# A change to a kernel

A Trainium2 kernel in raw Bass. Each change is traced through the code before it is run; then its result is given, and at the end why.

## The inputs

From the reference program:

~~~python
kernel_name = 'mk_gnn_preln_d4_gnn_r32_9aa2c1'
~~~

The reference program's inputs, by name, type and shape:

~~~text
x: float32 [3125, 256]
src: int32 [50000]
dst: int32 [50000]
edge_attr_5: float32 [50000, 5]
edge_weight: float32 [50000]
L0_gnn_edge_rep: float32 [6250, 256]
L0_gnn_W1: float32 [512, 256]
L0_gnn_g1: float32 [256]
L0_gnn_b1: float32 [256]
L0_gnn_W2a: float32 [256, 512]
L0_gnn_g2a: float32 [512]
L0_gnn_b2a: float32 [512]
L0_gnn_W2b: float32 [512, 256]
L0_gnn_g2b: float32 [256]
L0_gnn_b2b: float32 [256]
L0_gnn_epsilon: float32 []
L1_gnn_lin0_w: float32 [256, 256]
L1_gnn_lin0_b: float32 [256]
L1_gnn_conv_w: float32 [3, 256, 256]
L2_gnn_weight: float32 [256, 256]
L2_gnn_attn_l: float32 [4, 64]
L2_gnn_attn_r: float32 [4, 64]
L3_gnn_W1: float32 [256, 256]
L3_gnn_b1: float32 [256]
L3_gnn_W2: float32 [256, 256]
L3_gnn_b2: float32 [256]
L3_gnn_wa1: float32 [256]
L3_gnn_ba1: float32 [1]
L3_gnn_wa2: float32 [256]
L3_gnn_ba2: float32 [1]
~~~

## The kernel

This version passes the check below. Parts that the changes do not touch are left out, as marked.

~~~python
from contextlib import ExitStack
import concourse.bass as bass
from concourse import mybir
ALU = mybir.AluOpType
ACT = mybir.ActivationFunctionType
F32 = mybir.dt.float32
F32R = mybir.dt.float32r
I32 = mybir.dt.int32
AX_X = mybir.AxisListType.X
P = 128
N = 3125
E = 50000
H = 256
NT = -(-N // P)
NP = NT * P
LAST = N - (NT - 1) * P
BLK = 448
NB = -(-N // BLK)
LD = NB * BLK
JH = H // P
HALF = 7
# ... lines 22 to 29 left out
SPARE = NP * LD
MROWS = ITER * P
assert MROWS >= NP + P
ZW = NP * LD // (ITER * P)
assert ZW * ITER * P == NP * LD and ZW <= LD
COPIES = 3
HEADS = 4
OC = H // HEADS
XW = H + 2 * HEADS
GROUPS = ((0, 4), (4, 3))
UW = 2 * BLK
RING = 6
ROWS = 4
ALPHA = 0.9
# ... lines 44 to 54 stand in the diff
def chain_per(c):
    return len([j for j in range(2 * HALF) if j % COPIES == c])
def chain_before(i, j):
    return chain_per(j % COPIES) * i + j // COPIES
# ... lines 59 to 62 left out
        self.sem, self.n, self.extra = sem, 0, 0
# ... lines 64 to 71 left out
def loop(eng, count, body, signals=()):
# ... lines 73 to 79 left out
    for s in signals:
        assert s.n == start[s] + 2 * per[s]
# ... lines 82 to 85 left out
    return range(b0 + 2 * h, min(b0 + nb, b0 + 2 * h + 2))
def unit_keys(gi, h):
    return [(GROUPS[gi][0], j, b) for j in range(JH) for b in unit_blocks(gi, h)]
# ... lines 89 to 95 stand in the diff
    def add(stage, keys, who):
        plan.extend((stage, k, who) for k in keys)
    add("hT", tg, "V")
    add("P", pairs, "A")
    add("erT", tg, "V")
    add("Q", pairs, "A")
    add("mean", [(0,), (1,)], "V")
    add("agg0", dense, "V")
    add("h2", [(j, b) for j in range(2 * JH) for b in range(NB)], "A")
    add("h3", [(j, b) for j in range(JH) for b in range(NB)], "A")
    add("back0", pairs, "V")
    add("gT1", tg, "V")
    add("x0", [(j, b) for j in range(JH) for b in range(NB)], "A")
    add("x0n", pairs, "V")
    add("dinv", [(g,) for g in range(-(-NT // 4))], "V")
    for li in range(3):
        add(f"agg1{li}", dense, "V")
        add(f"cv{li}", pairs, "V")
    add("gT2", tg, "V")
    add("xt", [(t,) for t in range(NT)], "A")
    add("gT3", tg, "V")
    add("xi", [(j, b) for j in range(JH) for b in range(NB)], "A")
    add("a1", [(b,) for b in range(NB)], "A")
    add("xj", pairs, "V")
    add("agg3", dense, "V")
    add("back3", pairs, "V")
    return plan
def gnn_kernel(nc, x, src, dst, edge_weight, edge_rep, W1, g1, b1, W2a, g2a, b2a, W2b, g2b, b2b,
# ... lines 124 to 126 left out
    number = {(s, k): g for g, (s, k, _) in enumerate(plan)}
    nth, seen = [], {"A": 0, "V": 0}
    for _, _, who in plan:
        seen[who] += 1
        nth.append(seen[who])
    with ExitStack() as ctx:
        def sb(name, shape, dt=F32):
            return ctx.enter_context(nc.sbuf_tensor(name, shape, dt))
        def sem(name):
            return ctx.enter_context(nc.semaphore(name))
# ... lines 137 to 139 left out
        tab_p = nc.dram_tensor("tab_p", (NP, H), F32).ap()
        tab_q = nc.dram_tensor("tab_q", (NP, H), F32).ap()
        zbuf = nc.dram_tensor("zbuf", (P, CH, H), F32).ap()
        msum = [nc.dram_tensor(f"msum{c}", (MROWS, H), F32).ap() for c in range(COPIES)]
        tab_x = nc.dram_tensor("tab_x", (NP, XW), F32).ap()
        tab_l = nc.dram_tensor("tab_l", (NP, HEADS), F32).ap()
        counts_rows = counts[0:SPARE].rearrange("(r c) o -> r (c o)", c=LD)
        weights_rows = weights[0:SPARE].rearrange("(r c) o -> r (c o)", c=LD)
        W_ = NT * H
# ... lines 149 to 152 left out
        def view(at, *dims):
            n = 1
            for d in dims:
                n *= d
            v = reg[:, at:at + n]
            if len(dims) == 1:
                return v
            if len(dims) == 2:
                return v.rearrange("p (a b) -> p a b", a=dims[0])
            return v.rearrange("p (a b c) -> p a b c", a=dims[0], b=dims[1])
        RA, RB, RC, RD, RE, RF = (k * W_ for k in range(6))
        x_nat = view(RA, NT, H)
        g_nat = view(RB, NT, H)
        gT = view(RC, JH, NP)
# ... lines 167 to 171 left out
        gp = view(at, 2 * HALF, H); at += 2 * HALF * H
# ... lines 173 to 208 left out
        xj_tmp, oT = view(RD, NT, H), view(RC, JH, NP)
# ... lines 210 to 213 left out
        dinv_end = w2a_flat[:, 0:BLK]
        out_pair = [w2a_flat[:, BLK:BLK + 2 * H].rearrange("p (t c) -> p t c", c=H), w2b[:, 2:4, :]]
        lin0 = sb("lin0", [P, JH, H])
        conv = sb("conv", [P, 3 * JH, H])
        gatw = sb("gatw", [P, JH, XW])
        w31 = sb("w31", [P, JH, H])
        w32 = sb("w32", [P, JH, H])
        attn = w1[:, 0:2, :]
        attn_tmp = w1[:, 2:4, :]
# ... lines 223 to 245 left out
        stats = sb("stats", [P, 28, 6])
# ... lines 247 to 253 left out
        el = sb("el", [P, NT, HEADS])
        al = sb("al", [P, NT, HEADS])
        am = sb("am", [P, 2, NT])
        ps = [ctx.enter_context(nc.psum_tensor(f"ps{k}", [P, 512], F32)) for k in range(8)]
# ... lines 258 to 271 left out
        filled, drained_v, drained_a = sem("filled"), sem("drained_v"), sem("drained_a")
        drained = {"V": drained_v, "A": drained_a}
# ... lines 274 to 282 left out
        bn_var, bn_std, edge_bn, deg_var, deg_std = (
            sem("bn_var"), sem("bn_std"), sem("edge_bn"), sem("deg_var"), sem("deg_std"))
        z_loaded = [sem(f"z_loaded{h}") for h in range(2)]
# ... lines 286 to 292 stand in the diff
        lhs_in, lhs_high, lhs_low = sem("lhs_in"), sem("lhs_high"), sem("lhs_low")
        bnn_var, bnn_std, bnn_scale, bnn_relu = sem("bnn_var"), sem("bnn_std"), sem("bnn_scale"), sem("bnn_relu")
        sup_tail = sem("sup_tail")
        gat_w_ready, xt_stored, gi_ready, gat_loaded, edge_l, edge_x = (
# ... lines 297 to 304 stand in the diff
        def bcast(v, n):
            return v.unsqueeze(2).to_broadcast([v.shape[0], v.shape[1], n])
        def empty_bank(eng, g, also=()):
# ... lines 308 to 311 left out
        passes = ["agg0", "agg10", "agg11", "agg12", "agg3"]
# ... lines 313 to 316 left out
        def unit_width(q):
            return len(unit_blocks(unit(q)[1], q % 2)) * BLK
# ... lines 319 to 324 left out
        lhs_r = {at: rounded(f"lhs_r{at // W_}", at, W_) for at in sorted({at for pair in lhs_at for at in pair})}
        rows_r = {at: rounded(f"rows_r{k}", at, UW) for k, at in enumerate(sorted({at for pair in rows_at for at in pair}))}
        def lhs_split(pi, part):
            return lhs_r[lhs_at[pi][part]][:, :].rearrange("p (t c) -> p t c", c=H)
# ... lines 329 to 332 left out
        def lhs_step(pi, s):
            return {0: 0, 2: NSPLIT, 3: NSPLIT + NPAIR, 4: NSPLIT + 2 * NPAIR}[pi] + s + 1
# ... lines 335 to 349 left out
        def low_rows(q):
# ... lines 351 to 356 left out
            else:
                nc.vector.scalar_tensor_tensor(low, rows, dinv[:, t:t + 1], high, ALU.mult,
# ... lines 359 to 367 left out
        def _(sp):
            sp.wait_ge(memset_done, 1)
            for dst_t, dram, s in ((x_nat, x, x_loaded), (er_nat, edge_rep[0:N], er_loaded)):
                sp.dma_start(dst_t[:, 0:NT - 1, :], nat(dram)).then_inc(s, 16)
# ... lines 372 to 382 left out
            for tab in (tab_p, tab_q):
                sp.dma_start(tab[N:NP], zeros[0:NP - N, 0:H]).then_inc(tables_stored, 16)
            for k, (tab, nat_t) in enumerate(((tab_p, p_nat), (tab_q, g_nat))):
                sp.wait_ge(centred, k + 1)
                sp.dma_start(nat(tab), nat_t[:, 0:NT - 1, :]).then_inc(tables_stored, 16)
# ... lines 388 to 390 left out
            sp.dma_start(g1row, g1.unsqueeze(0).to_broadcast([P, H])).then_inc(late_rows, 16)
            sp.dma_start(b1row, b1.unsqueeze(0).to_broadcast([P, H])).then_inc(late_rows, 16)
# ... lines 393 to 395 left out
            sp.dma_start(gatw[:, :, 0:H], gat_w.rearrange("(j p) n -> p j n", p=P)).then_inc(w_loaded, 16)
# ... lines 397 to 407 left out
            def store_z(i):
                for h in range(2):
                    n = 2 * i + h
                    for k in (1, 3):
# ... lines 412 to 415 left out
                        if piece < COPIES:
                            sp.dma_start(msum[piece][bass.ds(P * i, P)], zeros[:, 0:H]).then_inc(zeroed_w, 16)
# ... lines 418 to 430 left out
                                 zbuf[:, bass.ds(HALF * n, HALF), :]).then_inc(z_loaded[h], 16)
            loop(sp, ITER, load_z)
            for c in range(COPIES):
# ... lines 434 to 441 stand in the diff
                    _, gi, t, h = unit(q)
                    c0 = unit_blocks(gi, h)[0] * BLK
                    if q == 0:
# ... lines 445 to 453 left out
            for pi in range(4):
                stream(pi)
                if pi == 0:
                    sp.wait_ge(filled, number["Q", (12,)] + 1)
                    sp.dma_start(attn[:, 0, :], attn_l.rearrange("h d -> (h d)").unsqueeze(0).to_broadcast([P, H])).then_inc(gat_loaded, 16)
                    sp.dma_start(attn[:, 1, :], attn_r.rearrange("h d -> (h d)").unsqueeze(0).to_broadcast([P, H])).then_inc(gat_loaded, 16)
            sp.wait_ge(drained_a, nth[number["xt", (NT - 1,)]])
            sp.dma_start(tab_x.rearrange("(t p) c -> p t c", p=P), xt_nat).then_inc(xt_stored, 16)
            sp.dma_start(tab_l.rearrange("(t p) c -> p t c", p=P), xt_nat[:, :, H:H + HEADS]).then_inc(xt_stored, 16)
            sp.wait_ge(filled, number["h3", (JH - 1, NB - 1)] + 1)
# ... lines 464 to 474 stand in the diff
            pool.memset(ones[:, :], 1.0).then_inc(consts_ready, 1)
            pool.wait_ge(consts_ready, 2)
# ... lines 477 to 483 left out
            pool.iota(rank[:, 2:3], [[0, 1]], base=NP, channel_multiplier=1, allow_small_or_imprecise_dtypes=True).then_inc(consts_ready, 1)
# ... lines 485 to 512 left out
            def add_weights(o, w):
                wait(pool, weight_added, 16 * w)
                pool.sem_inc(pool_go, 1)
                pool.indirect_dma_start(
                    weights, bass.IndirectOffsetOnAxis(ap=w_ix[:, o:o + 1], axis=0),
                    w_vals[:, o:o + 1], None, compute_op=ALU.add,
                ).then_inc(weight_added, 16)
            pool.wait_ge(zeroed_w, 16 * (1 + ITER * (4 + COPIES)))
            pool.wait_ge(cell_ready, NHALF + 1)
            def messages(i):
                for h in range(2):
                    n = 2 * i + h
                    for c in range(COPIES):
                        last = max(j for j in range((h + 1) * HALF) if j % COPIES == c)
                        wait(pool, m_added[c], 16 * (chain_before(i, last) + 1 - chain_per(c)))
                    wait(pool, weight_added, 16 * WP2 * (n - 1))
                    pool.sem_inc(pool_go, 1)
                    pool.tensor_copy(m_ix[:, h * HALF:(h + 1) * HALF], midx[:, bass.ds(HALF * n, HALF)])
                    weight_slots(h * HALF, WP2 * n, WP2)
                    for k in range(HALF):
                        j = h * HALF + k
                        wait(pool, m_out, 2 * HALF * i + j + 1)
                        wait(pool, m_added[j % COPIES], 16 * chain_before(i, j))
                        pool.sem_inc(pool_go, 1)
                        pool.indirect_dma_start(
                            msum[j % COPIES], bass.IndirectOffsetOnAxis(ap=m_ix[:, j:j + 1], axis=0),
                            mo[:, j, :], None, compute_op=ALU.add,
                        ).then_inc(m_added[j % COPIES], 16)
                        if k % 2 == 1 or k == HALF - 1:
                            add_weights(h * HALF + k // 2, WP2 * n + k // 2)
            loop(pool, ITER, messages, [slots])
            def tail(i):
                for h in range(2):
                    w = NHALF * WP2 + HALF * (2 * i + h)
                    pool.wait_ge(weight_added, 16 * (w - HALF))
                    pool.sem_inc(pool_go, 1)
                    weight_slots(h * HALF, w, HALF)
                    for k in range(HALF):
                        add_weights(h * HALF + k, w + k)
            loop(pool, WTAIL, tail, [slots])
# ... lines 553 to 567 left out
        def _(act):
            act_step = Signal(ctx.enter_context(nc.semaphore("act_step")))
            def emptied(ins):
                ins.then_inc(drained_a, 1)
            def layernorm(k):
                def apply(q):
                    act.wait_ge(ln_scale, k * (NT // LG) + q + 1)
                    for t in range(q * LG, (q + 1) * LG):
                        act.activation(g_nat[:, t, :], x_nat[:, t, :], ACT.Relu, bias=sc[:, 3, t:t + 1],
                                       scale=sc[:, 2, t:t + 1]).then_inc(ln_out, 1)
                for q in range(NT // LG):
                    act.wait_ge(ln_var, k * (NT // LG) + q + 1)
                    ts = slice(q * LG, (q + 1) * LG)
                    act.activation(sc[:, 1, ts], sc[:, 0, ts], ACT.Sqrt).then_inc(ln_std, 1)
                    if q:
                        apply(q - 1)
                apply(NT // LG - 1)
            def copy_pairs(stage, dest):
                for g in range(-(-NT // 2)):
                    q = number[stage, (g,)]
                    bank = empty_bank(act, q)
                    ts = tiles_of((g,), 2)
                    emptied(act.activation(dest[:, ts[0]:ts[-1] + 1, :],
                                           bank[:, 0:len(ts) * H].rearrange("p (t c) -> p t c", c=H), ACT.Copy))
            layernorm(0)
            copy_pairs("P", p_nat)
            act.wait_ge(drained_v, nth[number["hT", (JH - 1, 6)]])
            copy_pairs("Q", g_nat)
# ... lines 596 to 612 left out
            def sums(i):
                for h in range(2):
                    n = 2 * i + h
                    for k in range(HALF):
# ... lines 617 to 619 left out
                        wait(act, m_added[j % COPIES], 16 * (chain_before(i, j) + 1 - chain_per(j % COPIES)))
# ... lines 621 to 628 left out
            for h in range(2):
                for k in range(HALF):
# ... lines 631 to 633 left out
                    act.wait_ge(m_added[j % COPIES], 16 * (chain_before(i, j) + 1 - chain_per(j % COPIES)))
# ... lines 635 to 637 left out
            def high_lhs(pi, s, dest, got):
                act.wait_ge(lhs_in, lhs_step(pi, s))
                act.activation(dest, got, ACT.Copy).then_inc(lhs_high, 1)
            def high_steps(pi):
                for s in range(NSPLIT):
                    ts = slice(s * LG, (s + 1) * LG)
                    high_lhs(pi, s, lhs_split(pi, 0)[:, ts, :], view(lhs_at[pi][1], NT, H)[:, ts, :])
# ... lines 645 to 649 left out
            for stage, dest, nj in (("h2", h2T, 2 * JH), ("h3", h3T, JH)):
                if stage == "h3":
                    act.wait_ge(filled, number["h2", (2 * JH - 1, NB - 1)] + 1)
                for j in range(nj):
                    for b in range(NB):
                        bank = empty_bank(act, number[stage, (j, b)])
                        emptied(act.activation(dest[:, j, b * BLK:(b + 1) * BLK], bank[:, 0:BLK], ACT.Copy))
                r = 0 if stage == "h2" else 1
# ... lines 658 to 663 left out
            layernorm(1)
            act.wait_ge(w_loaded, 16 * LOADS)
            act.wait_ge(bnn_relu, 3 * JH)
            act.wait_ge(filled, number["h3", (JH - 1, NB - 1)] + 1)
            for j in range(JH):
                for b in range(NB):
                    bank = empty_bank(act, number["x0", (j, b)])
                    emptied(act.activation(x0T[:, j, b * BLK:(b + 1) * BLK], bank[:, 0:BLK], ACT.Relu,
# ... lines 672 to 674 left out
            for li in range(3):
                for gi in range(NPAIR) if li else ():
                    ts = slice(2 * gi, min(NT, 2 * gi + 2))
                    high_lhs(1 + li, gi, lhs_split(1, 0)[:, ts, :], out_pair[gi % 2][:, 0:ts.stop - ts.start, :])
                high_pass(1 + li, ROWS)
                if li < 2:
                    for q in range((2 + li) * PU, (2 + li) * PU + ROWS):
                        high_rows(q)
            layernorm(2)
            for t in range(NT):
                bank = empty_bank(act, number["xt", (t,)])
                emptied(act.activation(xt_nat[:, t, :], bank[:, 0:XW], ACT.Copy))
            act.wait_ge(exp_in, 1)
            act.activation(al[:, :, :], al[:, :, :], ACT.Exp).then_inc(exp_out, 1)
            layernorm(3)
            for j in range(JH):
                for b in range(NB):
                    bank = empty_bank(act, number["xi", (j, b)])
                    emptied(act.activation(xiT[:, j, b * BLK:(b + 1) * BLK], bank[:, 0:BLK], ACT.Identity,
                                           bias=vec[:, V0["ab1"] + j:V0["ab1"] + j + 1]))
            for b in range(NB):
                bank = empty_bank(act, number["a1", (b,)])
                emptied(act.activation(a1row[:, b * BLK:(b + 1) * BLK], bank[:, 0:BLK], ACT.Identity,
                                       bias=epsc[:, 1:2]))
            act.wait_ge(xj_ready, 1)
            act.wait_ge(drained_a, nth[number["a1", (NB - 1,)]])
            high_steps(4)
            def sigmoid(u):
# ... lines 703 to 705 left out
                c0 = unit_blocks(gi, h)[0] * BLK
# ... lines 707 to 715 left out
        def _(pe):
            def open_bank(g):
                if g >= 8:
                    who = plan[g - 8][2]
# ... lines 720 to 727 stand in the diff
                            if done is not None:
                                pe.wait_ge(done, base + t + 1)
                            m = pe.transpose(bank[:, (t - ts[0]) * P:(t - ts[0] + 1) * P],
                                             src_nat[:, t, j * P:(j + 1) * P], ident[:, :])
                        m.then_inc(filled, 1)
            def node_rows(stage, lhs, rhs, width=H, per=2, nk=JH, base=0, block_ready=None):
                for gi in range(-(-NT // per)):
                    bank = open_bank(number[stage, (gi,)])
                    ts = tiles_of((gi,), per)
                    if block_ready:
                        wait_block(block_ready, min(NB - 1, ((ts[-1] + 1) * P - 1) // BLK))
# ... lines 739 to 744 left out
            def wait_block(name, b):
                for b0, nb in GROUPS:
                    if b0 <= b < b0 + nb:
                        pe.wait_ge(drained_v, nth[number[name, (b0, JH - 1, b)]])
            def node_cols(stage, w, rhs, nj, nk, ready=None, block_ready=None):
                for j in range(nj):
                    for b in range(NB):
                        bank = open_bank(number[stage, (j, b)])
                        if block_ready and j == 0:
                            wait_block(block_ready, b)
                        for k in range(nk):
                            if ready is not None and j == 0 and b == 0:
                                pe.wait_ge(*ready(k))
# ... lines 758 to 767 stand in the diff
                            m = pe.transpose(bank[:, o:o + P], src_T[:, j, t * P:(t + 1) * P], ident[:, :])
                    m.then_inc(filled, 1)
            def dense(pi):
                name = passes[pi]
                for q in range(pi * PU, (pi + 1) * PU):
                    _, gi, t, h = unit(q)
                    blocks = unit_blocks(gi, h)
                    if gi == 0 and h == 0:
                        if pi == 1:
                            pe.wait_ge(drained_v, nth[number["x0n", (t // 2,)]])
                        else:
                            pe.wait_ge(lhs_low, lhs_step(pi, t // LG if pi in (0, 4) else t // 2))
                    pe.wait_ge(rows_low, q + 1)
                    high, low = rows_split(pi, q), low_part(q)
                    for j in range(JH):
                        lhs = [lhs_split(pi, part)[:, t, j * P:(j + 1) * P] for part in range(2)]
                        for part, rows in ((0, high), (0, low), (1, high)):
                            for b in blocks:
# ... lines 786 to 789 left out
                                c = (b - blocks[0]) * BLK
                                m = pe.matmul(bank[:, 0:BLK], lhs[part], rows[:, c:c + BLK], start=first, stop=last)
# ... lines 792 to 796 left out
            to_T("hT", g_nat, ln_out, 0)
            pe.wait_ge(w1_loaded, 16)
            pe.wait_ge(drained_v, nth[number["hT", (JH - 1, 6)]])
# ... lines 800 to 802 left out
            pe.wait_ge(drained_v, nth[number["erT", (JH - 1, 6)]])
            node_rows("Q", erT, w1, base=JH)
            for k, nat_t in enumerate((p_nat, g_nat)):
                bank = open_bank(number["mean", (k,)])
                pe.wait_ge(drained_a, nth[number["P" if k == 0 else "Q", (12,)]])
# ... lines 808 to 811 left out
            pe.wait_ge(drained_v, nth[g])
            pe.wait_ge(drained_a, nth[number["Q", (12,)]])
# ... lines 814 to 816 left out
            pe.matmul(stat_bank[:, :], junk[:, :], x_nat[:, 0:2, :], start=True, stop=False, skip_group_check=True)
# ... lines 818 to 881 left out
            node_cols("h2", w2a, uT, 2 * JH, JH, block_ready="agg0")
# ... lines 883 to 885 left out
            back("back0", h3T)
            to_T("gT1", g_nat, ln_out, NT)
            pe.wait_ge(drained_v, nth[number["gT1", (JH - 1, 6)]])
            node_cols("x0", lin0, gT, JH, JH)
            pe.wait_ge(drained_a, nth[number["x0", (JH - 1, NB - 1)]])
            pe.wait_ge(sup_tail, 1)
            back("x0n", x0T)
# ... lines 893 to 899 left out
            for li in range(3):
                dense(1 + li)
                if li == 0:
                    pe.wait_ge(conv_loaded, 16)
                node_rows(f"cv{li}", supT, conv, base=li * JH, block_ready=f"agg1{li}")
            to_T("gT2", g_nat, ln_out, 2 * NT)
            pe.wait_ge(drained_v, nth[number["gT2", (JH - 1, 6)]])
            pe.wait_ge(gat_w_ready, 1)
            node_rows("xt", gT, gatw, width=XW, per=1)
            to_T("gT3", g_nat, ln_out, 3 * NT)
            pe.wait_ge(drained_v, nth[number["gT3", (JH - 1, 6)]])
            node_cols("xi", w31, gT, JH, JH)
            pe.wait_ge(xi_ready, 1)
            for b in range(NB):
                bank = open_bank(number["a1", (b,)])
                for k in range(JH):
                    m = pe.matmul(bank[:, 0:BLK], vec[:, V0["wa1"] + k:V0["wa1"] + k + 1].to_broadcast([P, P]),
                                  xiT[:, k, b * BLK:(b + 1) * BLK], start=(k == 0), stop=(k == JH - 1))
# ... lines 918 to 926 stand in the diff
            loop_signals = [step]
            def do(ins):
                v.wait_ge(step.sem, step.on(ins))
            def emptied(ins):
                ins.then_inc(drained_v, 1)
            def after(g):
                v.wait_ge(drained_v, nth[g])
            def layernorm(k, ready=lambda q: None):
                def scales(q):
                    ts = slice(q * LG, (q + 1) * LG)
                    v.wait_ge(ln_std, k * (NT // LG) + q + 1)
                    do(v.reciprocal(sc[:, 2, ts], sc[:, 1, ts]))
                    v.scalar_tensor_tensor(sc[:, 3, ts], mv[:, ts, 0], -1.0, sc[:, 2, ts], ALU.mult, ALU.mult).then_inc(ln_scale, 1)
                for q in range(NT // LG):
                    ready(q)
                    ts = slice(q * LG, (q + 1) * LG)
                    for t in range(q * LG, (q + 1) * LG):
                        last = v.bn_stats(stats[:, t, :], x_nat[:, t, :])
                    do(last)
                    for t in range(q * LG, (q + 1) * LG):
                        last = v.bn_aggr(mv[:, t, :], stats[:, t, :])
                    do(last)
                    v.tensor_scalar(sc[:, 0, ts], mv[:, ts, 1], BN_EPS, None, ALU.add).then_inc(ln_var, 1)
                    if q:
# ... lines 951 to 958 stand in the diff
            def pair_bank(stage, gi):
# ... lines 960 to 970 stand in the diff
            v.memset(junk, 0.0).then_inc(memset_done, 1)
            v.wait_ge(x_loaded, 48)
            layernorm(0)
            copy_T("hT", gT)
            copy_T("erT", erT)
            for k, nat_t in enumerate((p_nat, g_nat)):
                bank = empty_bank(v, number["mean", (k,)])
                v.tensor_scalar(mean_row, bank[:, 0:H], 1.0 / N, None, ALU.mult).then_inc(drained_v, 1)
                after(number["mean", (k,)])
# ... lines 980 to 993 left out
            do(v.scalar_tensor_tensor(table[:, :, 3], table[:, :, 4], -float(P), table[:, :, 1], ALU.mult, ALU.add))
            v.wait_ge(consts_ready, 8)
            for f, hi, lo in ((5, 1, 0), (6, 0, 1)):
                do(v.scalar_tensor_tensor(table[:, :, f], table[:, :, hi], float(LD), table[:, :, lo], ALU.mult, ALU.add))
                do(v.tensor_scalar(table[:, :, f], table[:, :, f], rank[:, 1:2], None, ALU.subtract))
            do(v.memset(cw[:, :, :, 0:1], 1.0))
            v.memset(stats[:, 0, 0:1], 0.0).then_inc(row_free, 1)
# ... lines 1001 to 1007 left out
            def equal(n, h, k):
# ... lines 1009 to 1014 left out
                v.tensor_scalar(low[s], cols[:, :], slot[:, h, k, 3:4], slot[:, h, k, 2:3], ALU.is_equal, ALU.mult)
                v.tensor_scalar(high[:, s, :], cols[:, 0:NT], slot[:, h, k, 4:5], None, ALU.is_equal)
                v.wait_ge(step.sem, sd)
                v.scalar_tensor_tensor(eqp[s], bank[:, 0:P], slot[:, h, k, 0:1], eqd[s], ALU.is_equal,
                                       ALU.mult).then_inc(eq_ready, 1)
                do(v.tensor_tensor_reduce(junk, eqd[s], prior[:, :], 1.0, 0.0, ALU.mult, ALU.add, first_d[:, h, k:k + 1]))
                wait(v, eq_ready, c + 1)
                do(v.tensor_tensor_reduce(junk, eqp[s], prior[:, :], 1.0, 0.0, ALU.mult, ALU.add, first_p[:, h, k:k + 1]))
            def cells(n, h):
# ... lines 1024 to 1026 left out
                got = ps[2][:, 0:2 * HALF].rearrange("p (k f) -> p k f", f=2)
                v.tensor_copy(vals[:, h * HALF:(h + 1) * HALF], got[:, :, 0])
                v.tensor_copy(wval[:, cs], got[:, :, 1])
# ... lines 1030 to 1032 left out
                v.tensor_tensor(mslot[:, h, :], mslot[:, h, :], first_d[:, h, :], ALU.mult)
                v.tensor_tensor(cell_f[:, h, :, 0], slot[:, h, :, 5], first_p[:, h, :], ALU.mult)
                do(v.tensor_tensor(cell_f[:, h, :, 1], slot[:, h, :, 6], first_p[:, h, :], ALU.mult))
# ... lines 1036 to 1064 left out
            v.wait_ge(late_rows, 32)
            v.wait_ge(cell_ready, NHALF + 1)
            do(v.tensor_scalar(brow, ps[4][:, 0:H], 1.0 / E, None, ALU.mult))
            do(v.tensor_tensor(arow, brow, brow, ALU.mult))
            do(v.scalar_tensor_tensor(arow, ps[4][:, H:2 * H], 1.0 / E, arow, ALU.mult, ALU.subtract))
# ... lines 1070 to 1073 left out
            do(v.tensor_tensor(sc[:, 2, :], ps[3][:, 0:NT], dinv[:, :], ALU.mult))
# ... lines 1075 to 1078 left out
            do(v.tensor_tensor(arow, arow, g1row, ALU.mult))
            do(v.tensor_tensor(brow, brow, arow, ALU.mult))
# ... lines 1081 to 1083 left out
            do(v.tensor_tensor(dinv[:, :], dinv[:, :], sc[:, 2, :], ALU.mult))
            def m_half(n, h, i_of):
# ... lines 1086 to 1089 left out
                do(v.tensor_tensor(zin[:, hs, :], zin[:, hs, :], arow.unsqueeze(1).to_broadcast([P, HALF, H]), ALU.mult))
# ... lines 1091 to 1103 left out
                m_equal(i, 1)
                m_half(2 * i + 2, 0, i + 1)
            loop(v, ITER - 1, phase2, loop_signals)
# ... lines 1107 to 1113 stand in the diff
                                ALU.subtract).then_inc(lhs_low, 1)
            def low_step(pi, s):
                ts = slice(s * LG, (s + 1) * LG)
                low_lhs(pi, s, ts, view(lhs_at[pi][1], NT, H)[:, ts, :])
            def low_pair(pi, gi):
                ts = slice(2 * gi, min(NT, 2 * gi + 2))
                low_lhs(pi, gi, ts, out_pair[gi % 2][:, 0:ts.stop - ts.start, :])
            for s in range(NSPLIT + 1):
# ... lines 1122 to 1127 stand in the diff
                    low_step(0, s - 1)
            v.wait_ge(w_loaded, 16 * LOADS)
            do(v.tensor_scalar(epsc[:, 3:4], epsc[:, 0:1], 1.0, None, ALU.add))
            def drain_agg0(gi):
                for key in group_keys(gi):
                    bank = empty_bank(v, number["agg0", key])
                    _, j, b = key
                    bs = slice(b * BLK, (b + 1) * BLK)
# ... lines 1136 to 1141 stand in the diff
                        v.wait_ge(drained_a, nth[number[stage, (j, b)]])
                        last = v.bn_stats(stats[:, j * NB + b, :], src_T[:, j, b * BLK:min(N, (b + 1) * BLK)])
                do(last)
                for j in range(nj):
                    last = v.bn_aggr(mv[:, j, :], stats[:, j * NB:(j + 1) * NB, :])
                do(last)
                v.tensor_scalar(sc[:, 0, 0:nj], mv[:, 0:nj, 1], BN_EPS, None, ALU.add).then_inc(bnn_var, 1)
                v.wait_ge(bnn_std, r + 1)
                do(v.reciprocal(sc[:, 2, 0:nj], sc[:, 1, 0:nj]))
                do(v.tensor_tensor(sc[:, 2, 0:nj], sc[:, 2, 0:nj], vec[:, V0[gam]:V0[gam] + nj], ALU.mult))
# ... lines 1152 to 1159 stand in the diff
            v.memset(supT[:, :, LD:NP], 0.0).then_inc(sup_tail, 1)
            v.wait_ge(filled, number["x0", (JH - 1, NB - 1)] + 1)
            for gi in range(NPAIR):
                ts, got = pair_bank("x0n", gi)
                do(v.tensor_copy(lhs_split(1, 0)[:, ts, :], got))
                emptied(v.tensor_tensor(lhs_split(1, 1)[:, ts, :], got, lhs_split(1, 0)[:, ts, :].bitcast(F32),
                                        ALU.subtract))
            for gi in range(-(-NT // 4)):
# ... lines 1168 to 1172 left out
                for row, lo, a, z in pieces:
                    ins = v.tensor_scalar(row[:, a - lo:z - lo], bank[:, a - o:z - o], 1.0 - ALPHA, None, ALU.mult)
                    if z < end:
                        do(ins)
                emptied(ins)
            after(number["dinv", (6,)])
            def drain_agg1(li, gi):
                for key in group_keys(gi):
                    bank = empty_bank(v, number[f"agg1{li}", key])
                    _, j, b = key
                    bs = slice(b * BLK, (b + 1) * BLK)
                    scale_row = dinv_row[:, bs] if b < NB - 1 else dinv_end
                    do(v.tensor_tensor(supT[:, j, bs], bank[:, 0:BLK], scale_row, ALU.mult))
                    emptied(v.scalar_tensor_tensor(supT[:, j, bs], x0T[:, j, bs], ALPHA, supT[:, j, bs],
                                                   ALU.mult, ALU.add))
            for q in range(PU, PU + ROWS):
                low_rows(q)
            for li in range(3):
                low_pass(1 + li, ROWS, lambda gi: drain_agg1(li, gi))
# ... lines 1192 to 1224 stand in the diff
            v.wait_ge(xt_stored, 32)
            do(v.tensor_tensor(al[:, :, :], el[:, :, :], xt_edge[:, :, H + HEADS:XW], ALU.add))
            do(v.scalar_tensor_tensor(al[:, :, :], al[:, :, :], 0.01, al[:, :, :], ALU.mult, ALU.max))
            do(v.tensor_reduce(am[:, 0, :], al[:, :, :], AX_X, ALU.max))
            v.tensor_tensor(al[:, :, :], al[:, :, :], bcast(am[:, 0, :], HEADS), ALU.subtract).then_inc(exp_in, 1)
            v.wait_ge(exp_out, 1)
            do(v.tensor_reduce(am[:, 0, :], al[:, :, :], AX_X, ALU.add))
            do(v.reciprocal(am[:, 1, :], am[:, 0, :]))
            do(v.tensor_tensor(al[:, :, :], al[:, :, :], bcast(am[:, 1, :], HEADS), ALU.mult))
            for hd in range(HEADS):
                last = v.tensor_tensor(mix[:, :, hd * OC:(hd + 1) * OC], xt_edge[:, :, hd * OC:(hd + 1) * OC],
                                       al[:, :, hd:hd + 1].to_broadcast([P, NT, OC]), ALU.mult)
# ... lines 1237 to 1239 left out
            for hd in range(HEADS):
                last = v.tensor_tensor(x_nat[:, :, hd * OC:(hd + 1) * OC], x_nat[:, :, hd * OC:(hd + 1) * OC],
                                       mix[:, :, 0:OC], ALU.add)
            do(last)
            layernorm(3)
            copy_T("gT3", gT)
            v.wait_ge(ln_out, 4 * NT)
            do(v.tensor_tensor(x_nat, x_nat, g_nat, ALU.add))
            for j in range(JH):
                for b in range(NB):
                    v.wait_ge(drained_a, nth[number["xi", (j, b)]])
                    bs = slice(b * BLK, (b + 1) * BLK)
                    last = v.scalar_tensor_tensor(xiT[:, j, bs], xiT[:, j, bs], 0.2, xiT[:, j, bs], ALU.mult, ALU.max)
            last.then_inc(xi_ready, 1)
            v.wait_ge(gat_loaded, 64)
            for gi in range(-(-NT // 2)):
                ts, got = pair_bank("xj", gi)
                n = ts.stop - ts.start
                emptied(v.tensor_tensor(xj_nat[:, ts, :], got, ab2row.unsqueeze(1).to_broadcast([P, n, H]), ALU.add))
            after(number["xj", (12,)])
            for s in range(NSPLIT):
                ts = slice(s * LG, (s + 1) * LG)
                v.scalar_tensor_tensor(xj_nat[:, ts, :], xj_nat[:, ts, :], 0.2, xj_nat[:, ts, :], ALU.mult,
                                       ALU.max).then_inc(lhs_in, 1)
            v.wait_ge(lhs_in, lhs_step(4, NSPLIT - 1))
            v.wait_ge(filled, number["a1", (NB - 1,)] + 1)
            do(v.tensor_tensor(xj_tmp, xj_nat, wa2row.unsqueeze(1).to_broadcast([P, NT, H]), ALU.mult))
            do(v.tensor_reduce(a2[:, :], xj_tmp, AX_X, ALU.add))
            v.tensor_scalar(a2[:, :], a2[:, :], epsc[:, 2:3], None, ALU.add).then_inc(xj_ready, 1)
            def drain_out(gi):
                for key in group_keys(gi):
                    bank = empty_bank(v, number["agg3", key])
                    _, j, b = key
                    emptied(v.tensor_copy(oT[:, j, b * BLK:(b + 1) * BLK], bank[:, 0:BLK]))
            for s in range(NSPLIT):
                low_step(4, s)
            def count_att(u):
# ... lines 1277 to 1279 left out
                v.tensor_tensor(ring[q % RING][:, 0:w], att[u % ROWS][:, 0:w], ring[q % RING][:, 0:w],
                                ALU.mult).then_inc(att_mul, 1)
            count_att(0)
            count_att(1)
            for u in range(PU):
                if u + 2 < PU:
                    count_att(u + 2)
                if u == GU + DRAIN_AT:
                    drain_out(0)
# ... lines 1289 to 1296 stand in the diff
        'L3_gnn_b1', 'L3_gnn_W2', 'L3_gnn_b2', 'L3_gnn_wa1', 'L3_gnn_ba1', 'L3_gnn_wa2', 'L3_gnn_ba2']
def kernel(**inputs):
    import numpy as _np
# ... lines 1300 to 1314 left out
~~~

## The check

Each version is built for the chip and then run in the instruction-level simulator with its race detector on. The run must end, and the outputs must be finite and agree with the reference within bounds. A version can fail by a data race, a semaphore race, a deadlock, NaN or inf, wrong values, a read of memory that it has not written, or a refusal by the build. The simulator fills memory that was never written with NaN and refuses most reads of bytes that still belong to an earlier tile.

## Change 1, to the kernel above

~~~diff
--- before.py
+++ after.py
@@ -44,11 +44,13 @@
 VECS = (("g2a", 4), ("b2a", 4), ("g2b", 2), ("b2b", 2), ("lin0_b", 2), ("ab1", 2), ("wa1", 2))
 V0 = {name: sum(n for _, n in VECS[:k]) for k, (name, _) in enumerate(VECS)}
 LOADS = 6 + len(VECS) + 3
-WP2 = 4
+WP2 = 5
 WTAIL = (CH - NHALF * WP2) // (2 * HALF)
 assert WTAIL * 2 * HALF + NHALF * WP2 == CH
 LAG = 3
 NPAIR = -(-NT // 2)
+OUTT = 8
+assert (NT - 1) % OUTT == 0
 LG = 5
 DRAIN_AT = 3
 NSPLIT = NT // LG
@@ -89,7 +91,7 @@
 def group_keys(gi):
     return unit_keys(gi, 0) + unit_keys(gi, 1)
 def psum_plan():
-    tg = [(j, g) for j in range(JH) for g in range(-(-NT // 4))]
+    tg = [(j, g) for g in range(-(-NT // 4)) for j in range(JH)]
     pairs = [(g,) for g in range(-(-NT // 2))]
     dense = [key for gi in range(len(GROUPS)) for key in group_keys(gi)]
     plan = []
@@ -286,7 +288,7 @@
         affine, relu_done, m_rows, m_eq, m_sum, m_out, m_prep = (
             sem("affine"), sem("relu_done"), sem("m_rows"), sem("m_eq"), sem("m_sum"), sem("m_out"), sem("m_prep"))
         m_added = [sem(f"m_added{c}") for c in range(COPIES)]
-        en_loaded, en_ready = sem("en_loaded"), sem("en_ready")
+        en_loaded = [sem(f"en_loaded{s}") for s in range(NSPLIT)]
         ring_full = [sem(f"ring_full{k}") for k in range(RING)]
         ring_used, att_sig, att_mul = sem("ring_used"), sem("att_sig"), sem("att_mul")
         rows_high, rows_low = sem("rows_high"), sem("rows_low")
@@ -297,8 +299,8 @@
             sem("gat_w_ready"), sem("xt_stored"), sem("gi_ready"), sem("gat_loaded"), sem("edge_l"), sem("edge_x"))
         gi_cleared = sem("gi_cleared")
         exp_in, exp_out = sem("exp_in"), sem("exp_out")
-        late_rows, xi_ready, xj_ready, out_t, out_ready, stored = (
-            sem("late_rows"), sem("xi_ready"), sem("xj_ready"), sem("out_t"), sem("out_ready"), sem("stored"))
+        late_rows, xi_ready, xj_ready, out_t, stored = (
+            sem("late_rows"), sem("xi_ready"), sem("xj_ready"), sem("out_t"), sem("stored"))
         row_free, tail0 = sem("row_free"), sem("tail0")
         def nat(d, rows=NP):
             return d[0:(NT - 1) * P].rearrange("(t p) c -> p t c", p=P)
@@ -434,8 +436,10 @@
                 sp.wait_ge(m_added[c], 16 * chain_total(c))
             sp.wait_ge(m_eq, CH)
             sp.wait_ge(m_out, CH)
-            for c, r in enumerate((RB, RE, RF)):
-                sp.dma_start(view(r, NT, H), msum[c][0:NP].rearrange("(t p) c -> p t c", p=P)).then_inc(en_loaded, 16)
+            for s in range(NSPLIT):
+                for c, r in enumerate((RB, RE, RF)):
+                    sp.dma_start(view(r, NT, H)[:, s * LG:(s + 1) * LG, :],
+                                 msum[c][s * LG * P:(s + 1) * LG * P].rearrange("(t p) c -> p t c", p=P)).then_inc(en_loaded[s], 16)
             def stream(pi):
                 rows = counts_rows if pi in (0, 4) else weights_rows
                 for q in range(pi * PU, (pi + 1) * PU):
@@ -464,11 +468,14 @@
             sp.dma_start(ab2row, ab2.unsqueeze(0).to_broadcast([P, H])).then_inc(gat_loaded, 16)
             sp.dma_start(wa2row, wa2.unsqueeze(0).to_broadcast([P, H])).then_inc(gat_loaded, 16)
             stream(4)
-            sp.wait_ge(out_ready, 1)
-            sp.dma_start(nat(out), x_nat[:, 0:NT - 1, :]).then_inc(stored, 16)
+            for k, t0 in enumerate(range(0, NT - 1, OUTT)):
+                sp.wait_ge(drained_v, nth[number["back3", ((t0 + OUTT - 1) // 2,)]])
+                sp.dma_start(out[t0 * P:(t0 + OUTT) * P].rearrange("(t p) c -> p t c", p=P),
+                             x_nat[:, t0:t0 + OUTT, :]).then_inc(stored, 16)
+            sp.wait_ge(drained_v, nth[number["back3", (NPAIR - 1,)]])
             sp.dma_start(out[(NT - 1) * P:(NT - 1) * P + 48], x_nat[0:48, NT - 1, :]).then_inc(stored, 16)
             sp.dma_start(out[(NT - 1) * P + 48:N], x_nat[48:LAST, NT - 1, :]).then_inc(stored, 16)
-            sp.wait_ge(stored, 48)
+            sp.wait_ge(stored, 16 * ((NT - 1) // OUTT + 2))
         @block.gpsimd
         def _(pool):
             pool.memset(ident[:, :], 0.0).then_inc(consts_ready, 1)
@@ -720,8 +727,8 @@
                     pe.wait_ge(drained[who], nth[g - 8])
                 return ps[g % 8]
             def to_T(stage, src_nat, done, base):
-                for j in range(JH):
-                    for gi in range(-(-NT // 4)):
+                for gi in range(-(-NT // 4)):
+                    for j in range(JH):
                         bank = open_bank(number[stage, (j, gi)])
                         ts = tiles_of((gi,), 4)
                         for t in ts:
@@ -758,10 +765,14 @@
                             m = pe.matmul(bank[:, 0:BLK], w[:, k, j * P:(j + 1) * P], rhs[:, k, b * BLK:(b + 1) * BLK],
                                           start=(k == 0), stop=(k == nk - 1))
                         m.then_inc(filled, 1)
-            def back(stage, src_T):
+            def back(stage, src_T, block_ready=None, tail=None):
                 for gi in range(-(-NT // 2)):
                     bank = open_bank(number[stage, (gi,)])
                     ts = tiles_of((gi,), 2)
+                    if block_ready:
+                        wait_block(block_ready, min(NB - 1, ((ts[-1] + 1) * P - 1) // BLK))
+                    if tail and gi == NPAIR - 1:
+                        pe.wait_ge(tail, 1)
                     for t in ts:
                         for j in range(JH):
                             o = (t - ts[0]) * H + j * P
@@ -918,9 +929,7 @@
                 m.then_inc(filled, 1)
             node_rows("xj", gT, w32)
             dense(4)
-            pe.wait_ge(drained_v, nth[number["agg3", group_keys(1)[-1]]])
-            pe.wait_ge(out_t, 1)
-            back("back3", oT)
+            back("back3", oT, block_ready="agg3", tail=out_t)
         @block.vector
         def _(v):
             step = Signal(ctx.enter_context(nc.semaphore("dve_step")))
@@ -951,8 +960,8 @@
                         scales(q - 1)
                 scales(NT // LG - 1)
             def copy_T(stage, dest):
-                for j in range(JH):
-                    for gi in range(-(-NT // 4)):
+                for gi in range(-(-NT // 4)):
+                    for j in range(JH):
                         bank = empty_bank(v, number[stage, (j, gi)])
                         ts = tiles_of((gi,), 4)
                         emptied(v.tensor_copy(dest[:, j, ts[0] * P:(ts[-1] + 1) * P], bank[:, 0:len(ts) * P]))
@@ -960,11 +969,13 @@
                 bank = empty_bank(v, number[stage, (gi,)])
                 ts = tiles_of((gi,), 2)
                 return slice(ts[0], ts[-1] + 1), bank[:, 0:len(ts) * H].rearrange("p (t c) -> p t c", c=H)
-            def add_pairs(stage):
-                for gi in range(-(-NT // 2)):
+            def step_pairs(q):
+                return range(-(-q * LG // 2), -(-min(NT, (q + 1) * LG) // 2))
+            def add_pairs(stage, pairs):
+                for gi in pairs:
                     ts, got = pair_bank(stage, gi)
                     emptied(v.tensor_tensor(x_nat[:, ts, :], x_nat[:, ts, :], got, ALU.add))
-                after(number[stage, (12,)])
+                after(number[stage, (pairs[-1],)])
             v.memset(x_nat[:, NT - 1, :], 0.0)
             v.memset(er_nat[:, NT - 1, :], 0.0).then_inc(memset_done, 1)
             v.memset(zeros, 0.0).then_inc(memset_done, 1)
@@ -1107,7 +1118,6 @@
             m_equal(ITER - 1, 0)
             m_half(NHALF - 1, 1, ITER - 1)
             m_equal(ITER - 1, 1)
-            v.wait_ge(en_loaded, 48)
             def low_lhs(pi, s, ts, got):
                 v.wait_ge(lhs_high, lhs_step(pi, s))
                 v.tensor_tensor(lhs_split(pi, 1)[:, ts, :], got, lhs_split(pi, 0)[:, ts, :].bitcast(F32),
@@ -1122,6 +1132,7 @@
                 if s < NSPLIT:
                     ts = slice(s * LG, (s + 1) * LG)
                     en = view(RE, NT, H)[:, ts, :]
+                    v.wait_ge(en_loaded[s], 16 * COPIES)
                     do(v.tensor_tensor(en, en, g_nat[:, ts, :], ALU.add))
                     v.tensor_tensor(en, en, view(RF, NT, H)[:, ts, :], ALU.add).then_inc(lhs_in, 1)
                 if s:
@@ -1136,6 +1147,13 @@
                     emptied(v.scalar_tensor_tensor(uT[:, j, bs], gT[:, j, bs], epsc[:, 3:4], bank[:, 0:BLK],
                                                    ALU.mult, ALU.add))
             low_pass(0, 0, drain_agg0)
+            v.wait_ge(gat_loaded, 32)
+            for side in range(2):
+                for j in range(JH):
+                    do(v.tensor_tensor(attn_tmp[:, 0, :], gatw[:, j, 0:H], attn[:, side, :], ALU.mult))
+                    do(v.tensor_reduce(gatw[:, j, H + side * HEADS:H + (side + 1) * HEADS],
+                                       attn_tmp[:, 0, :].rearrange("p (h d) -> p h d", h=HEADS), AX_X, ALU.add))
+            v.memset(stats[:, 0, 0:1], 0.0).then_inc(gat_w_ready, 1)
             for r, (stage, src_T, nj, gam, bet) in enumerate((("h2", h2T, 2 * JH, "g2a", "b2a"), ("h3", h3T, JH, "g2b", "b2b"))):
                 for j in range(nj):
                     for b in range(NB):
@@ -1152,8 +1170,7 @@
                 do(v.tensor_tensor(sc[:, 3, 0:nj], mv[:, 0:nj, 0], sc[:, 2, 0:nj], ALU.mult))
                 v.tensor_tensor(sc[:, 3, 0:nj], vec[:, V0[bet]:V0[bet] + nj], sc[:, 3, 0:nj], ALU.subtract).then_inc(bnn_scale, 1)
             v.memset(h3T[:, :, LD:NP], 0.0).then_inc(tail0, 1)
-            add_pairs("back0")
-            layernorm(1)
+            layernorm(1, lambda q: add_pairs("back0", step_pairs(q)))
             copy_T("gT1", gT)
             v.wait_ge(filled, number["h3", (JH - 1, NB - 1)] + 1)
             v.memset(x0T[:, :, LD:NP], 0.0)
@@ -1192,33 +1209,27 @@
                 if li < 2:
                     for q in range((2 + li) * PU, (2 + li) * PU + ROWS):
                         low_rows(q)
-                for gi in range(NPAIR):
+                for gi in range(NPAIR) if li < 2 else ():
                     ts, got = pair_bank(f"cv{li}", gi)
-                    n = ts.stop - ts.start
-                    if li < 2:
-                        pair = out_pair[gi % 2][:, 0:n, :]
-                        if gi >= 2:
-                            v.wait_ge(lhs_low, lhs_step(2 + li, gi - 2))
-                        emptied(v.scalar_tensor_tensor(pair, got, 0.0, lhs_split(1, 0)[:, ts, :].bitcast(F32), ALU.max, ALU.add))
-                        after(number[f"cv{li}", (gi,)])
-                        v.tensor_tensor(pair, pair, lhs_split(1, 1)[:, ts, :].bitcast(F32), ALU.add).then_inc(lhs_in, 1)
-                        if gi:
-                            low_pair(2 + li, gi - 1)
-                    else:
-                        emptied(v.scalar_tensor_tensor(g_nat[:, ts, :], got, 0.0, lhs_split(1, 0)[:, ts, :].bitcast(F32), ALU.max, ALU.add))
-                        after(number[f"cv{li}", (gi,)])
-                        do(v.tensor_tensor(g_nat[:, ts, :], g_nat[:, ts, :], lhs_split(1, 1)[:, ts, :].bitcast(F32), ALU.add))
-                        do(v.tensor_tensor(x_nat[:, ts, :], x_nat[:, ts, :], g_nat[:, ts, :], ALU.add))
+                    pair = out_pair[gi % 2][:, 0:ts.stop - ts.start, :]
+                    if gi >= 2:
+                        v.wait_ge(lhs_low, lhs_step(2 + li, gi - 2))
+                    emptied(v.scalar_tensor_tensor(pair, got, 0.0, lhs_split(1, 0)[:, ts, :].bitcast(F32), ALU.max, ALU.add))
+                    after(number[f"cv{li}", (gi,)])
+                    v.tensor_tensor(pair, pair, lhs_split(1, 1)[:, ts, :].bitcast(F32), ALU.add).then_inc(lhs_in, 1)
+                    if gi:
+                        low_pair(2 + li, gi - 1)
                 if li < 2:
                     low_pair(2 + li, NPAIR - 1)
-            layernorm(2)
-            v.wait_ge(gat_loaded, 32)
-            for side in range(2):
-                for j in range(JH):
-                    do(v.tensor_tensor(attn_tmp[:, 0, :], gatw[:, j, 0:H], attn[:, side, :], ALU.mult))
-                    do(v.tensor_reduce(gatw[:, j, H + side * HEADS:H + (side + 1) * HEADS],
-                                       attn_tmp[:, 0, :].rearrange("p (h d) -> p h d", h=HEADS), AX_X, ALU.add))
-            v.memset(stats[:, 0, 0:1], 0.0).then_inc(gat_w_ready, 1)
+            def last_layer(q):
+                for gi in step_pairs(q):
+                    ts, got = pair_bank("cv2", gi)
+                    pair = out_pair[gi % 2][:, 0:ts.stop - ts.start, :]
+                    emptied(v.scalar_tensor_tensor(pair, got, 0.0, lhs_split(1, 0)[:, ts, :].bitcast(F32), ALU.max, ALU.add))
+                    do(v.tensor_tensor(x_nat[:, ts, :], x_nat[:, ts, :], lhs_split(1, 1)[:, ts, :].bitcast(F32), ALU.add))
+                    after(number["cv2", (gi,)])
+                    do(v.tensor_tensor(x_nat[:, ts, :], x_nat[:, ts, :], pair, ALU.add))
+            layernorm(2, last_layer)
             copy_T("gT2", gT)
             v.wait_ge(edge_l, 16 * NT)
             v.wait_ge(edge_x, 16 * NT)
@@ -1289,8 +1300,7 @@
                 low_rows(4 * PU + u)
             drain_out(1)
             v.memset(oT[:, :, LD:NP], 0.0).then_inc(out_t, 1)
-            add_pairs("back3")
-            v.memset(stats[:, 0, 0:1], 0.0).then_inc(out_ready, 1)
+            add_pairs("back3", range(NPAIR))
 _INS = ['x', 'src', 'dst', 'edge_weight', 'L0_gnn_edge_rep', 'L0_gnn_W1', 'L0_gnn_g1', 'L0_gnn_b1', 'L0_gnn_W2a',
         'L0_gnn_g2a', 'L0_gnn_b2a', 'L0_gnn_W2b', 'L0_gnn_g2b', 'L0_gnn_b2b', 'L0_gnn_epsilon', 'L1_gnn_lin0_w',
         'L1_gnn_lin0_b', 'L1_gnn_conv_w', 'L2_gnn_weight', 'L2_gnn_attn_l', 'L2_gnn_attn_r', 'L3_gnn_W1',
~~~

### Trace

1. The diff by hunk, in order:
 - `WP2` goes 4 → 5; `OUTT = 8` is added. Touched: `WTAIL`, `weight_slots`, the `weight_added` waits, the output stores.
 - `tg` order becomes g outer, j inner (PSUM plan of hT, erT, gT1..3).
 - `en_loaded` becomes NSPLIT semaphores; `en_ready` and `out_ready` go.
 - SP loads `msum` in NSPLIT pieces into RB, RE, RF.
 - SP stores `out` in OUTT chunks gated by `drained_v`; the final `stored` count changes.
 - `to_T` and `copy_T` swap their loops.
 - `back` gains `block_ready` and `tail`; back3 uses them.
 - `step_pairs` is added and `add_pairs` takes a range.
 - The vector wait on `en_loaded` moves into the split loop.
 - The attention-weight block moves to just after `low_pass(0, 0, drain_agg0)`.
 - back0 additions and the cv2 drain move into layernorm's `ready` callback.

2. Constants. NT = 25, NP = 3200, LD = 7*448 = 3136. The lines defining CH, ITER and NHALF are left out. The printed uses (`HALF * n` with n = 2i + h, `ITER * P`, `m_eq` to CH) fit ITER = 28, NHALF = 56, CH = 392. Then ZW = 10035200/3584 = 2800, whole and at most 3136. WTAIL = (392 − 280)/14 = 8, and 8*14 + 280 = 392, so the assert holds. With 4 it was 168/14 = 12. The build-time assertion does not object.

3. Does the code that issues the weight additions follow WP2? In `messages` the call is `if k % 2 == 1 or k == HALF - 1: add_weights(h * HALF + k // 2, WP2 * n + k // 2)`. With HALF = 7, k = 1, 3, 5, 6 satisfy it, giving k // 2 = 0, 1, 2, 3. That is four calls per half, and no hunk edits this line. `weight_slots(h * HALF, WP2 * n, WP2)` is asked for five slots, so slot 4 gets no addition.

4. Run by hand. Each addition begins with `wait(pool, weight_added, 16 * w)` and ends with `.then_inc(weight_added, 16)`.
 - n = 0: w = 0, 1, 2, 3; waits 0, 16, 32, 48; after them `weight_added` reaches 64.
 - n = 1 (i = 0, h = 1): the opening wait is 16*5*0 = 0 and passes. At k = 1, w = 5, so the wait is for 80. Only four additions exist before it, so the value stops at 64.
 
 Under WP2 = 4 the same spot had w = 4 and a wait of 64, which was met.

5. Can anything else raise `weight_added` to 80? The printed increment is the one inside `add_weights`, which follows the wait in the Pool's own program. The later `tail` is also Pool code behind this point. The body of `wait` and of `weight_slots` is left out; in the passing version the index w equals exactly the number of earlier additions, so the printed threshold was consistent with a plain wait. The Pool remains at this wait.

6. Who then stops? The Pool no longer issues message additions from n = 1, k = 2 on. SP waits for `m_added[c], 16 * chain_total(c)` before loading `msum`. Vector waits for `en_loaded[s]`, and ACT for `m_added` in `sums`. None can finish. Even if this wait were met, `tail` starts with w = 56*5 = 280 and waits for 16*273 = 4368, against 56*4*16 = 3584 supplied.

7. The reordered plan, which runs before this point. New tg is (0,0),(1,0),(0,1)...(1,6). `to_T`, `copy_T` and the plan use the same nesting, so bank g % 8 is opened and drained in plan order. The waits on `(JH - 1, 6)` still name the last item of the stage. `pe.wait_ge(done, base + t + 1)` precedes the transposes of tile t for both j. No race arises there.

8. `step_pairs`, LG = 5: q = 0 gives 0..2, q = 1 gives 3..4, q = 2 gives 5..7, q = 3 gives 8..9, q = 4 gives 10..12. Tiles 0–5 are ready for q = 0, which needs 0–4; q = 4 ends at tile 24. `after(number[stage, (pairs[-1],)])` waits for the drain before `bn_stats`. In `last_layer` both updates of `x_nat` pass through `do`, so the statistics see them.

9. `en_loaded[s]`: three DMAs of 16 each against `16 * COPIES` = 48, with one semaphore per piece. Rows s*640 to (s+1)*640 match tiles 5s..5s+4, and s = 4 ends at 3200 = NP. This closes.

10. Attention weights moved: do their sources arrive first? `gat_loaded, 32` is awaited. The other 32 counts come from DMAs that SP issues after `filled` passes the last h3, and h3 lies behind vector statistics placed after this block, so 32 can only mean the two attention rows. `gatw[:, :, 0:H]` is covered by the earlier `w_loaded, 16 * LOADS`. The rows are loaded after stream(0), which the vector's own agg0 pass drains, so no cycle appears. The `stats` memset precedes the new `bn_stats` into `stats[:, 0, :]`. Both are writes on the vector queue, which the Trainium skill describes as strict FIFO with the next operation starting after the pipeline drains unless not held; this place lies far past the stall.

11. Output. t0 = 0, 8, 16 wait for back3 pairs 3, 7, 11, covering tiles 0–7, 8–15, 16–23. The last tile waits for pair 12. There are 3 + 2 = 5 stores, and 16*(24//8 + 2) = 80. `back3` waits for `agg3` blocks, and for `out_t` at pair 12, which covers the tail columns 3136–3199. The removed `out_ready` is replaced by these `drained_v` waits.

12. Weighing. The rearrangements close on the printed lines. The one fault is WP2 = 5 against four issued additions per half: the second half waits for 80 with 64 available. It does not depend on schedule and comes in the first loop trip, before any output. The forecast is a hang.

Verdict before the run: it deadlocks (chance of passing: 3 in 100).

### Result

The version deadlocked.

~~~text
DeadlockException: Deadlock detected!
simulate(): machine quiescent with 10 timeline(s) still parked — deadlock:
  Core 0: PL waits for an instruction of its own.
  The program has branches, so an instruction said to be still to come may never run.
  Core 0: PL is stuck at I-1846 (EventSemaphore, just before kernel.py:523): weight_added (Sem143) is 64 and must be >= 80. PL I-1849 (DMACopy, kernel.py:523) would add 16, but comes 2 instructions after this wait, on the same engine; 39 more instructions would add to it.
  Core 0: DVE is stuck at I-17181 (FusedRegOps, just before kernel.py:1110): m_rows (Sem156) is 28 and must be >= 30. PE I-5948 (Matmult, kernel.py:888) adds 1 on each pass of its loop, and PE is stuck in that loop at I-6059; 13 more instructions would add to it.
  Core 0: ACT is stuck at I-2964 (Activation, kernel.py:628): m_added0 (Sem161) is 48 and must be >= 64. PL I-1855 (DMACopy, kernel.py:544) would add 16, but comes 5 instructions after I-1846, where PL is stuck; 6 more instructions would add to it.
  Core 0: PE is stuck at I-6059 (Matmult, kernel.py:885): m_out (Sem159) is 23 and must be >= 24. ACT I-2887 (Activation, kernel.py:628) adds 1 on each pass of its loop, and ACT is stuck in that loop at I-2964; 27 more instructions would add to it.
  Core 0: SP is stuck at I-17086 (FusedRegOps, just before kernel.py:432): m_sum (Sem158) is 25 and must be >= 28. PE I-5976 (Matmult, kernel.py:885) adds 1 on each pass of its loop,
~~~

## Trying a fix

Steps 3 to 5 found this fault: `weight_added` is 64 and must be >= 80, since `WP2 = 5` gives the second half w = 5 after four additions. The repair must issue `WP2` additions per half; deriving them from `WP2` keeps the new split and also feeds `tail`.

~~~diff
--- before.py
+++ after.py
@@ -546,6 +546,6 @@
                             mo[:, j, :], None, compute_op=ALU.add,
                         ).then_inc(m_added[j % COPIES], 16)
-                        if k % 2 == 1 or k == HALF - 1:
-                            add_weights(h * HALF + k // 2, WP2 * n + k // 2)
+                        if k < WP2:
+                            add_weights(h * HALF + k, WP2 * n + k)
             loop(pool, ITER, messages, [slots])
             def tail(i):
~~~

Now k = 0 to 4 issues five additions with w = 5n to 5n + 4, so every threshold equals the count of earlier additions, and `tail` starts at 280. Five slots fit the seven per half that `tail` already uses. Each addition still waits for all earlier ones, so slots are reused safely. The remaining risk is a second fault in the large later part, which the stall hid, especially where left-out views may share regions with `g_nat`. Chance of passing: 85 in 100.

The patched version failed with a data race.

~~~text
RaceCondition: Single-core race (core 0)
WRITE(stats) without proper synchronization with prior op WRITE(stats) which is DVE instruction #5219, but this WRITE is only synchronized with DVE instructions through #5218.
Prior Instruction I-14824 : DVE Memset wait:S[dve_step]>=1487 out=[dt.float32@stats_set:[[168, 128], [1, 1]]] mode=Const constant=0  update:S[gat_w_ready]++1
Current Instruction I-14826 : DVE BNStats wait:S[drained_a]>=27 out=[dt.float32@stats_set:[[168, 128], [1, 6]]] in=[dt.float32@reg_set+25600:[[38400, 128], [1, 448]]] 
~~~

### A second try, on top of the first

The first fault is gone: the Pool passes its additions, and a race that the stall hid now shows. Instruction I-14824 is the `stats` Memset that raises `gat_w_ready`; I-14826 is the first `h2` BNStats, which writes elements 0 to 5 of the same rows. Its wait, `drained_a` >= 27, concerns ACT; it is synchronized with DVE only through #5218, and the memset is #5219. The change moved the attention block in front of these statistics, and its closing memset bypasses `do`, signalling only `gat_w_ready`, on which Vector never waits. So step 10's reliance on queue order falls short. A repair can make Vector wait for that completion. `gat_w_ready` reaches 1 exactly there, so a wait beside the memset suffices and leaves the tensor engine's signal and the block's new place intact.

~~~diff
--- before.py
+++ after.py
@@ -1155,4 +1155,5 @@
                                        attn_tmp[:, 0, :].rearrange("p (h d) -> p h d", h=HEADS), AX_X, ALU.add))
             v.memset(stats[:, 0, 0:1], 0.0).then_inc(gat_w_ready, 1)
+            v.wait_ge(gat_w_ready, 1)
             for r, (stage, src_T, nj, gam, bet) in enumerate((("h2", h2T, 2 * JH, "g2a", "b2a"), ("h3", h3T, JH, "g2b", "b2b"))):
                 for j in range(nj):
~~~

The wait puts completion of the memset before every later Vector write to `stats`. It cannot deadlock, since its only increment precedes it on the same engine, and the tensor engine only waits on that semaphore. The printed callbacks in `layernorm(1)` and `layernorm(2)` order their `x_nat` updates through `after` or `do`. What remains is a further race or overlap in the not yet reached part, where several views are left out. Chance of passing: 83 in 100.

The patched version passed the check.

The run confirms both patches together; the patched version was not run on a chip. The wait gives the memset and the statistics the order they lacked and no more. It gives up their overlap; the additions are now bunched at k = 0 to 4. The first patch also rests on the left-out body of `weight_slots`, which has to fill five slots per half; only the passing run speaks for it. The rearranging hunks were not tested alone.

## Why change 1 failed

The rule for the first fault comes from the code and the message: a wait must not ask for more than can be supplied by increments that do not themselves come behind that wait. Before the change `WP2 = 4` matched the four calls per half. A chip would also hang, since its sequencer would wait on the same semaphore; this is not run.

The rule for the second comes from the race report: a later Vector write to the same bytes needs a wait or an explicit drain that covers the earlier Vector write's completion. Program order did not satisfy the check. A signal that only another engine awaits does not supply that order, unless the first engine then waits for something which that engine does after its own wait. Whether the two writes could land in the wrong order on a chip was not tried.

Before the change the memset stood after `layernorm(2)`. `copy_T("gT2", gT)` and the many `do` steps of the attention and edge work came between it and the next write to `stats`, in `layernorm(3)`. A `do` wait on a later Vector instruction also covered the memset. Moved in front of the `h2` statistics, it had only a wait on `drained_a` behind it, which counts another engine's work.

The trace in hindsight. Steps 3 and 4 decided the deadlock.

Step 6 is wrong about where two engines stop. The waits it names, "SP waits for `m_added[c], 16 * chain_total(c)`" and "Vector waits for `en_loaded[s]`", are in the code, but neither was reached; the message has SP parked earlier at `m_sum` (25, needs 28) and DVE at `m_rows` (28, needs 30). Its ACT wait is right, and its tail numbers, 4368 against 3584, recount correctly.

Steps 3 and 5 lean on the left-out bodies of `weight_slots` and `wait`; the message settles `wait`.

Step 7 says that the reordered plan "runs before this point". That holds for `hT` and `erT` only; `gT1`, `gT2` and `gT3` come after the stall.

Step 10 found the pair of writes to `stats` but let queue order stand for a wait, and the second run reported exactly that pair as a race. Step 12's "The rearrangements close on the printed lines" and "The one fault is WP2 = 5" are therefore false: the deadlock hid a second fault in a moved block.

To carry over. When a constant that numbers semaphore additions is changed, count by hand how many calls the issuing condition makes per stride of the numbering (here one half) and compare that with the stride, then compute the wait of the first addition in the second stride. When a block is moved, look at its last write and the next write to the same bytes, and name the wait between them.
